# A change to a kernel

A Trainium2 kernel in raw Bass. Each change is traced through the code before it is run; then its result is given, and at the end why.

## The inputs

The reference program's inputs, by name, type and shape:

~~~text
L0_attn_input_states: float32 [2, 512, 512]
L0_attn_in_proj_w: float32 [18560, 512]
L0_attn_conv_w: float32 [10240, 1, 4]
L0_attn_conv_b: float32 [10240]
L0_attn_dt_bias: float32 [128]
L0_attn_A_log: float32 [128]
L0_attn_D: float32 [128]
L0_attn_norm_w: float32 [8192]
L0_attn_out_w: float32 [512, 8192]
L0_ffn_w1: float32 [1376, 512]
L0_ffn_w3: float32 [1376, 512]
L0_ffn_w2: float32 [512, 1376]
L0_ffn_lora_A1: float32 [16, 512]
L0_ffn_lora_B1: float32 [1376, 16]
L0_ffn_lora_A3: float32 [16, 512]
L0_ffn_lora_B3: float32 [1376, 16]
L0_ffn_lora_A2: float32 [16, 1376]
L0_ffn_lora_B2: float32 [512, 16]
~~~

## The kernel

This version passes the check below. Parts that the changes do not touch are left out, as marked.

~~~python
from contextlib import ExitStack
import concourse.bass as bass
from concourse import mybir
F32 = mybir.dt.float32
F32R = mybir.dt.float32r
ALU = mybir.AluOpType
ACT = mybir.ActivationFunctionType
P = 128
BATCH, SEQ, HID = 2, 512, 512
TOK = BATCH * SEQ
KT = HID // P
HEADS, HDIM, GROUPS = 128, 64, 8
GH = HEADS // GROUPS
GCH = GH * HDIM
CT = GCH // P
INTER = HEADS * HDIM
CHUNKS = TOK // P
SEQ_CHUNKS = SEQ // P
TILES = CT + 2
HALVES = TILES * BATCH
TAPS = 4
CONV = INTER + 2 * GROUPS * P
FFN = 1376
FT = -(-FFN // P)
FLAST = FFN - (FT - 1) * P
RANK = 16
LORA_SCALE = 32.0 / 16.0
EPS = 1e-5
QUARTERS = 4
QH = GH // QUARTERS
RING = 2
# ... lines 32 to 38 stand in the diff
FLATE = 3
CB_AT, COPY_AT, SCORES_AT = 8, 11, 13
# ... lines 41 to 47 stand in the diff
NPAR = TILES * TAPS + TILES + CT
CONV_B0 = TILES * TAPS
NORM0 = CONV_B0 + TILES
CUM, DT, ELAST, ECUM = range(4)
def head_u(b):
    return 3 * b + 2
def head_dt(b):
    return 3 * BATCH + (4 + 2 * SEQ_CHUNKS) * b + 3
def head_cum(b):
    return head_dt(b) + 1 + SEQ_CHUNKS
def head_last(b):
    return head_cum(b) + SEQ_CHUNKS
def act_e(b):
    return BATCH + b + 1
def act_sig(b):
    return 2 * BATCH + 1 + b + 1
def act_ln(b):
    return 3 * BATCH + 1 + b + 1
def act_elast(b):
    return 4 * BATCH + 1 + 2 * (b + 1)
ACT_CDEC = act_elast(BATCH - 1) + 1
UP_ORDER = [(0, 0), (1, 0), (0, 1), (1, 1)] + [(m, b) for m in range(2, FT) for b in range(BATCH)]
def up_done(m):
    return UP_ORDER.index((m, BATCH - 1)) + 1
def rows_of(m):
    return P if m < FT - 1 else FLAST
def build(nc, x_in, wx_in, w_in, wdt_in, par_in, dt_bias_in, a_log_in, d_in,
          w1_in, w3_in, w2_in, la_in, lb_in, l2_in, out):
    rows_dram = nc.dram_tensor("cum_scratch", (CHUNKS, HEADS, P), F32, kind="Internal").ap()
    cols_dram = nc.dram_tensor("cols_scratch", (GROUPS, P, 4 * CHUNKS * GH), F32, kind="Internal").ap()
    cdec_dram = nc.dram_tensor("cdec_scratch", (HEADS, CHUNKS), F32, kind="Internal").ap()
    with ExitStack() as ctx:
        def sb(name, shape, dt=F32):
            return ctx.enter_context(nc.sbuf_tensor(name, shape, dt))
        def sem(name):
            return ctx.enter_context(nc.semaphore(name))
        x_h, x_l = sb("x_h", [P, KT, TOK], F32R), sb("x_l", [P, KT, TOK], F32R)
        wg_h, wg_l = sb("wg_h", [P, KT, GCH], F32R), sb("wg_l", [P, KT, GCH], F32R)
        ow_h, ow_l = sb("ow_h", [P, CT, HID], F32R), sb("ow_l", [P, CT, HID], F32R)
        wx_h, wx_l = sb("wx_h", [P, RING, PIECE], F32R), sb("wx_l", [P, RING, PIECE], F32R)
        gT_h, gT_l = sb("gT_h", [P, CT, P], F32R), sb("gT_l", [P, CT, P], F32R)
        raw = sb("raw", [P, 2 * RING, PIECE])
        raw_x, raw_w = raw[:, 0:RING, :], raw[:, RING:2 * RING, :]
        par = sb("par", [P, NPAR])
        acc = sb("acc", [P, CHUNKS, HID])
        ident = sb("ident", [P, P])
        causal = sb("causal", [P, P])
        minus_half = sb("minus_half", [P, 1])
        one = sb("one", [P, 1])
        cdecT = sb("cdecT", [P, CHUNKS])
        eps = sb("eps", [P, 1])
        stats = sb("stats", [P, CHUNKS, 6])
        moments = sb("moments", [P, CHUNKS, 2])
        inv_std = sb("inv_std", [P, CHUNKS])
        dt_bias = sb("dt_bias", [P, 1])
        a_log = sb("a_log", [P, 1])
        a_pos = sb("a_pos", [P, 1])
        x_ch = sb("x_ch", [P, CT, TOK])
        bcT = sb("bcT", [P, 2, TOK])
        cols = sb("cols", [P, 4, CHUNKS, GH])
        cdec = sb("cdec", [P, GH, CHUNKS])
        d_row = sb("d_row", [P, GH])
        cum0 = sb("cum0", [P, GH])
        decay = sb("decay", [P, GH, P])
        skip = sb("skip", [P, 2, GCH])
        xdt = sb("xdt", [P, 2, GCH])
        xw = sb("xw", [P, GCH])
        b_tok = sb("b_tok", [P, 2, P])
        cb = sb("cb", [P, 2, P])
        sg = sb("sg", [P, GCH])
        y = sb("y", [P, GCH])
        state = sb("state", [P, GCH])
        ssq = sb("ssq", [P, 2])
        mean_sq = sb("mean_sq", [P, 2])
        rstd = sb("rstd", [P, 2])
# ... lines 123 to 136 left out
        absz = lnp = decay[:, 0:8, :].rearrange("p h t -> p (h t)")
        expz = fix = decay[:, 8:16, :].rearrange("p h t -> p (h t)")
# ... lines 139 to 148 left out
        lora = decay[:, :, :].rearrange("p h t -> p (h t)")
# ... lines 150 to 157 left out
        bank = [ctx.enter_context(nc.psum_tensor(f"bank{i}", [P, 512], F32)) for i in range(8)]
        proj, xt, yb, cbb, ob = bank[0:2], bank[2:4], bank[4:6], bank[6], bank[7]
        conv_bank = proj + yb
        dt_bank = (cbb, ob)
        low_bank = yb
        def norm_bank(k, c):
            return (xt + yb)[c % 4] if k == 0 else cbb if c < CHUNKS - 1 else yb[1]
# ... lines 165 to 170 left out
        decay_loaded = [sem(f"decay_loaded{q}") for q in range(QUARTERS)]
# ... lines 172 to 174 left out
        cum0_loaded = sem("cum0_loaded")
# ... lines 176 to 181 left out
        pool_step = sem("pool_step")
# ... lines 183 to 187 left out
        xnT_psum = sem("xnT_psum")
        x_h_ready = sem("x_h_ready")
        x_l_ready = sem("x_l_ready")
        dt_psum = sem("dt_psum")
        act_head = sem("act_head")
        dve_head = sem("dve_head")
        cols_psum = sem("cols_psum")
        cols_out = sem("cols_out")
        wx_h_ready = sem("wx_h_ready")
        wx_l_ready = sem("wx_l_ready")
        w_h_ready = sem("w_h_ready")
        w_l_ready = sem("w_l_ready")
        ow_scaled = sem("ow_scaled")
        proj_ready = sem("proj_ready")
        tap_ready = sem("tap_ready")
        tap_step = sem("tap_step")
        conv_ready = sem("conv_ready")
        x_ready = sem("x_ready")
        xt_ready = sem("xt_ready")
        cb_psum = sem("cb_psum")
        x_copied = sem("x_copied")
        skip_ready = sem("skip_ready")
        xdt_ready = sem("xdt_ready")
# ... lines 211 to 218 stand in the diff
        z_psum = sem("z_psum")
        st_psum = sem("st_psum")
        gate_psum = sem("gate_psum")
        sg_ready = sem("sg_ready")
        y_sum = sem("y_sum")
        z_ready = sem("z_ready")
        y_total = sem("y_total")
        g_ready = sem("g_ready")
        sq_ready = sem("sq_ready")
        mean_ready = sem("mean_ready")
        rstd_ready = sem("rstd_ready")
        state_decayed = sem("state_decayed")
        state_ready = sem("state_ready")
        gT_psum = sem("gT_psum")
        gT_h_ready = sem("gT_h_ready")
        gT_l_ready = sem("gT_l_ready")
        o_psum = sem("o_psum")
        acc_ready = sem("acc_ready")
        la_h_ready = sem("la_h_ready")
        la_l_ready = sem("la_l_ready")
        lb_scaled = sem("lb_scaled")
        lb_h_ready = sem("lb_h_ready")
        lb_l_ready = sem("lb_l_ready")
# ... lines 242 to 271 left out
        def spread(ap, n):
            return ap.unsqueeze(2).broadcast_to([ap.shape[0], ap.shape[1], n])
        def cum_col(c, h):
            return cum0[:, h:h + 1] if c % CHUNKS == 0 else cols[:, CUM, c, h:h + 1]
# ... lines 276 to 282 left out
        def _(sp):
# ... lines 284 to 289 left out
            def load_cols(g):
                sp.dma_start(cols[:, :, :, :].rearrange("p k c h -> p (k c h)"), cols_dram[g]).then_inc(cols_loaded, 16)
                rows = cdec_dram.rearrange("(g h) c -> g (h c)", g=GROUPS)[g]
                sp.dma_start(cdec[:, :, :].rearrange("p h c -> p (h c)"),
                             rows.unsqueeze(0).broadcast_to([P, GH * CHUNKS])).then_inc(cols_loaded, 16)
                sp.dma_start(d_row[:, :], d_in[g].unsqueeze(0).broadcast_to([P, GH])).then_inc(cols_loaded, 16)
            def load_cum0(g):
                sp.dma_start(cum0[:, :], cols_dram[g, :, 0:GH]).then_inc(cum0_loaded, 16)
# ... lines 298 to 301 left out
            def load_decay(g, c, q):
                rows = rows_dram[c].rearrange("(n h) t -> n (h t)", h=QH)[g * QUARTERS + q]
                sp.dma_start(decay[:, q * QH:(q + 1) * QH, :].rearrange("p h t -> p (h t)"),
                             rows.unsqueeze(0).broadcast_to([P, QH * P])).then_inc(decay_loaded[q], 16)
# ... lines 306 to 330 left out
            def load_f(p):
                n = KT * rows_of(p // 2)
                src = (w1_in, w3_in)[p % 2][:, (p // 2) * PIECE:(p // 2) * PIECE + n]
                sp.dma_start(raw[:, p % FRAW, 0:n], src).then_inc(f_loaded[p % FRAW], 16)
            def scan(g, following):
# ... lines 336 to 350 left out
                for c in range(CHUNKS):
                    for q in range(QUARTERS):
                        sp.wait_ge(y_psum, (g * CHUNKS + c) * QUARTERS + q + 1)
# ... lines 354 to 370 left out
            for t in range(TILES):
                stream(0, t)
                if t == 4:
# ... lines 374 to 381 left out
                    for q in range(QUARTERS):
                        load_decay(0, 0, q)
                if t >= TILES - 4:
                    k = t - TILES + 4
                    for b in range(BATCH):
                        n = k * BATCH + b
                        sp.wait_ge(cols_out, n + 1)
                        dst = cols_dram.rearrange("g p (k b n) -> p g k b n", k=4, b=BATCH)[:, :, k, b, :]
                        sp.dma_start(dst, colsT[n % 4].rearrange("p (g n) -> p g n", g=GROUPS)).then_inc(cols_stored[n % 4], 16)
# ... lines 391 to 394 left out
            with sp.Fori(0, GROUPS - 1) as g:
                scan(g, g + 1)
                for t in range(TILES):
                    stream(g + 1, t)
            scan(GROUPS - 1, None)
            sp.dma_start(lora[:, 0:LA_COLS], la_in).then_inc(lora_loaded, 16)
            sp.dma_start(lb_raw, lb_in).then_inc(lora_loaded, 16)
            sp.wait_ge(g_ready, GROUPS * CHUNKS)
            sp.wait_ge(sq_ready, GROUPS * CHUNKS)
            sp.wait_ge(gT_psum, GROUPS * CHUNKS * 2)
            sp.dma_start(b2T, l2_in[:, 0:HID]).then_inc(lora2_loaded, 16)
            sp.dma_start(skip[0:RANK, 1, :], l2_in[:, HID:HID + GCH]).then_inc(lora2_loaded, 16)
            sp.dma_start(y[0:RANK, 0:FFN - GCH], l2_in[:, HID + GCH:HID + FFN]).then_inc(lora2_loaded, 16)
            for m in range(FT):
                sp.dma_start(w2_raw[m][0:rows_of(m), :], w2_in[0:rows_of(m), m, :]).then_inc(w2_loaded[m], 16)
            for p in range(FRAW, 2 * FT):
                sp.wait_ge(fw_l_ready, p - FRAW + 1)
                load_f(p)
            out_t = out.rearrange("(c p) n -> c p n", p=P)
            for c in range(CHUNKS):
                sp.wait_ge(result_ready, c + 1)
                sp.dma_start(out_t[c], acc[:, c, :]).then_inc(out_stored, 16)
            sp.wait_ge(out_stored, 16 * CHUNKS)
        @block.gpsimd
        def _(pool):
            pool.memset(ident[:, :], 0.0).then_inc(pool_step, 1)
            pool.memset(causal[:, :], 1.0).then_inc(pool_step, 1)
            pool.memset(one[:, :], 1.0).then_inc(pool_step, 1)
            pool.memset(minus_half[:, :], -0.5).then_inc(pool_step, 1)
            pool.memset(eps[:, :], EPS).then_inc(pool_step, 1)
            pool.wait_ge(pool_step, 5)
            pool.affine_select(out=ident[:, :], in_=ident[:, :], compare_op=ALU.not_equal, fill=1.0, base=0,
                               pattern=[[-1, P]], channel_multiplier=1).then_inc(const_ready, 1)
            pool.affine_select(out=causal[:, :], in_=causal[:, :], compare_op=ALU.is_ge, fill=0.0, base=0,
                               pattern=[[1, P]], channel_multiplier=-1).then_inc(const_ready, 1)
            def norm_inverse(k, c):
                n = k * CHUNKS + c
                pool.wait_ge(moments_ready, n + 1)
                pool.tensor_tensor(inv_std[:, c:c + 1], moments[:, c, 1:2], eps[:, :], ALU.add).then_inc(var_ready, 1)
                pool.wait_ge(var_ready, n + 1)
                pool.tensor_tensor(inv_std[:, c:c + 1], inv_std[:, c:c + 1], minus_half[:, :], ALU.pow).then_inc(inv_ready, 1)
            def wx_low(g, t):
                pool.wait_ge(wx_h_ready, g * TILES + t + 2)
                s = wx_slot(t)
                pool.tensor_tensor(wx_l[:, s, :], raw_x[:, s, :], wx_h[:, s, :].bitcast(F32),
                                   ALU.subtract).then_inc(wx_l_ready, 1)
            def w_low(g, w):
                pool.wait_ge(w_h_ready, g * WPIECES + w + 1)
                if w >= GATE_PIECES:
                    n = NORM0 + w - GATE_PIECES
                    pool.tensor_tensor(w_raw[w], w_raw[w], par[:, n:n + 1].broadcast_to([P, PIECE]),
                                       ALU.mult).then_inc(ow_scaled, 1)
                    pool.wait_ge(ow_scaled, g * CT + w - GATE_PIECES + 1)
                dst, src = w_part(w, wg_l, ow_l), w_part(w, wg_h, ow_h)
                pool.tensor_tensor(dst, w_raw[w], src.bitcast(F32), ALU.subtract).then_inc(w_l_ready, 1)
            def skip_of(g, c):
                pool.wait_ge(x_copied, g * CHUNKS + c + 1)
                s = per_head(skip[:, c % 2, :])
                pool.tensor_tensor(s, s, spread(d_row[:, :], HDIM), ALU.mult).then_inc(skip_ready, 1)
            for c in range(CHUNKS):
                norm_inverse(0, c)
                if c == 5:
                    wx_low(0, -1)
            wx_low(0, 0)
            wx_low(0, 1)
            def weights(g):
                pool.wait_ge(par_loaded, g * 16 + 16)
                for n in range(HALVES):
                    if n % BATCH == 1 and n // BATCH + RING < TILES:
                        wx_low(g, n // BATCH + RING)
                    if n in W_AT:
                        w_low(g, W_AT.index(n))
            def fw_low(p):
                n = KT * rows_of(p // 2)
                pool.wait_ge(fw_h_ready, p + 1)
                pool.tensor_tensor(fw_l[:, p % FSPLIT, 0:n], raw[:, p % FRAW, 0:n], fw_h[:, p % FSPLIT, 0:n].bitcast(F32),
                                   ALU.subtract).then_inc(fw_l_ready, 1)
            def scan(g, last):
                pool.wait_ge(cols_loaded, g * 48 + 48)
                skip_of(g, 0)
                for c in range(CHUNKS):
                    if c + 1 < CHUNKS:
                        skip_of(g, c + 1)
                    pool.wait_ge(sq_ready, g * CHUNKS + c + 1)
                    if c >= 2:
                        pool.wait_ge(acc_ready, g * CHUNKS + c - 1)
                    pool.tensor_tensor(mean_sq[:, c % 2:c % 2 + 1], ssq[:, c % 2:c % 2 + 1], eps[:, :],
                                       ALU.add).then_inc(mean_ready, 1)
                    pool.wait_ge(mean_ready, g * CHUNKS + c + 1)
                    pool.tensor_tensor(rstd[:, c % 2:c % 2 + 1], mean_sq[:, c % 2:c % 2 + 1], minus_half[:, :],
                                       ALU.pow).then_inc(rstd_ready, 1)
                    if last and c > 0:
                        norm_inverse(1, c - 1)
                    if last and c == CHUNKS - 2:
                        fw_low(0)
                        fw_low(1)
                    if not last and c >= CHUNKS - RING:
                        wx_low(g, TILES + c - CHUNKS + RING)
            weights(0)
            with pool.Fori(0, GROUPS - 1) as g:
                scan(g, False)
                weights(g + 1)
            scan(GROUPS - 1, True)
            pool.wait_ge(la_h_ready, 1)
            pool.tensor_tensor(la_l, la_raw, la_h.bitcast(F32), ALU.subtract).then_inc(la_l_ready, 1)
            fw_low(2)
            fw_low(3)
            norm_inverse(1, CHUNKS - 1)
            pool.wait_ge(inv_ready, 2 * CHUNKS)
            pool.wait_ge(lb_h_ready, FT)
            for m in range(FT):
                mid = slice(2 * RANK, 4 * RANK)
                pool.tensor_tensor(lb[m][mid, :], lb_raw[mid, m * P:m * P + rows_of(m)], lb[m][mid, :].bitcast(F32),
                                   ALU.subtract).then_inc(lb_l_ready, 1)
            pool.wait_ge(lb_l_ready, FT)
            for p in range(FRAW, 2 * FT):
                fw_low(p)
            for m in range(FT):
                r, s = rows_of(m), (2 * FT + m) % FSPLIT
                pool.wait_ge(w2_h_ready, m + 1)
                pool.tensor_tensor(fw_l[0:r, s, :], w2_raw[m][0:r, :], fw_h[0:r, s, :].bitcast(F32),
                                   ALU.subtract).then_inc(w2_l_ready, 1)
        @block.scalar
        def _(act):
            def norm_high(k, c):
                act.wait_ge(xnT_psum, k * CHUNKS + c + 1)
                act.activation(x_h[:, :, tok(c)], norm_bank(k, c)[:, :].rearrange("p (k t) -> p k t", k=KT),
                               ACT.Copy).then_inc(x_h_ready, 1)
            def wx_high(g, t):
# ... lines 524 to 532 left out
                act.activation(wx_h[:, s, :], raw_x[:, s, :], ACT.Copy).then_inc(wx_h_ready, 1)
            def w_high(g, w):
                act.wait_ge(w_loaded[w], g * 16 + 16)
                if w < GATE_PIECES:
                    last = act.activation(w_part(w, wg_h, ow_h), w_raw[w], ACT.Copy)
                else:
                    n = NORM0 + w - GATE_PIECES
                    last = act.activation(w_part(w, wg_h, ow_h), w_raw[w], ACT.Copy, scale=par[:, n:n + 1])
# ... lines 541 to 547 left out
            for b in range(BATCH):
                act.wait_ge(dt_psum, b + 1)
                act.activation(absz[:, seq(b)], dt_bank[b][:, :], ACT.Abs, bias=dt_bias[:, :]).then_inc(act_head, 1)
            for b in range(BATCH):
                act.wait_ge(act_head, b + 1)
                act.activation(expz[:, seq(b)], absz[:, seq(b)], ACT.Exp, scale=-1.0).then_inc(act_head, 1)
            act.activation(a_pos[:, :], a_log[:, :], ACT.Exp).then_inc(act_head, 1)
            wx_high(0, 1)
            for b in range(BATCH):
                act.activation(sigz[:, seq(b)], absz[:, seq(b)], ACT.Sigmoid).then_inc(act_head, 1)
            def head(n):
                if n == LN_AT:
                    act.wait_ge(act_head, act_sig(BATCH - 1))
                    for b in range(BATCH):
                        act.wait_ge(dve_head, head_u(b))
                        act.activation(lnp[:, seq(b)], onep[:, seq(b)], ACT.Ln).then_inc(act_head, 1)
                if n in ECUM_AT:
                    b = ECUM_AT.index(n)
                    act.wait_ge(dve_head, head_last(b))
                    act.activation(ecumT[:, seq(b)], ncumT[:, seq(b)], ACT.Exp, scale=-1.0).then_inc(act_head, 1)
                    act.activation(elastT[:, seq(b)], fix[:, seq(b)], ACT.Exp).then_inc(act_head, 1)
                    if b == BATCH - 1:
                        act.activation(cdecT[:, :], ncumT.rearrange("p (c t) -> p c t", c=CHUNKS)[:, :, P - 1], ACT.Exp,
                                       scale=-1.0).then_inc(act_head, 1)
                if n in COLS_AT:
                    k = COLS_AT.index(n)
                    if k == 0:
                        act.wait_ge(w_l_ready, RING + 4)
                    for b in range(BATCH):
                        m = k * BATCH + b
                        act.wait_ge(cols_psum, m + 1)
                        if m >= 4:
                            act.wait_ge(cols_stored[m % 4], 16)
# ... lines 581 to 590 stand in the diff
                if n >= 4:
                    act.wait_ge(x_ready, g * HALVES + n - 3)
                act.wait_ge(proj_ready, g * HALVES + n + 1)
                act.activation(conv[:, n % 4, :], conv_bank[n % 4][:, :], ACT.Identity,
                               bias=par[:, CONV_B0 + t:CONV_B0 + t + 1],
                               scale=par[:, t * TAPS + TAPS - 1:t * TAPS + TAPS]).then_inc(tap_ready, 1)
            def silu_of(g, n):
                t, b = n // BATCH, n % BATCH
                act.wait_ge(conv_ready, g * HALVES + n + 1)
                dst = bcT[:, t, :] if t < 2 else x_ch[:, t - 2, :]
                act.activation(dst[:, seq(b)], conv[:, n % 4, :], ACT.Silu).then_inc(x_ready, 1)
            def copy_x(g, c):
                if c >= 2:
                    act.wait_ge(y_sum, g * CHUNKS + c - 1)
                act.wait_ge(xdt_ready, g * CHUNKS + c + 1)
                for h in range(2):
                    last = act.activation(skip[:, c % 2, half(h)], xt[h][:, :], ACT.Copy)
                last.then_inc(x_copied, 1)
            def copy_b(g, c):
# ... lines 610 to 629 stand in the diff
                    act.wait_ge(sq_ready, g * CHUNKS + c)
                act.wait_ge(gate_psum, g * CHUNKS + c + 1)
                for h in range(2):
                    last = act.activation(sg[:, half(h)], proj[h][:, :], ACT.Silu)
                last.then_inc(sg_ready, 1)
            def gT_high(g, c):
                for h in range(2):
                    act.wait_ge(gT_psum, (g * CHUNKS + c) * 2 + h + 1)
                    act.activation(gT_h[:, h * 4:h * 4 + 4, :], yb[h][:, :].rearrange("p (k t) -> p k t", k=4),
                                   ACT.Copy).then_inc(gT_h_ready, 1)
            def fw_high(p):
                n = KT * rows_of(p // 2)
                act.wait_ge(f_loaded[p % FRAW], 16 * (p // FRAW) + 16)
                if p == 0:
                    act.wait_ge(gate_psum, GROUPS * CHUNKS)
                if p == FSPLIT - 1:
                    act.wait_ge(low_psum, 2 * BATCH - 2)
                if p >= FSPLIT:
                    act.wait_ge(h_psum, up_done((p - FSPLIT) // 2))
                act.activation(fw_h[:, p % FSPLIT, 0:n], raw[:, p % FRAW, 0:n], ACT.Copy).then_inc(fw_h_ready, 1)
            def convolve(g, beside=None):
                act.wait_ge(par_loaded, g * 16 + 16)
                for n in range(HALVES + SILU_LAG):
                    if n < HALVES:
                        tap_of(g, n)
                    if n >= SILU_LAG:
                        silu_of(g, n - SILU_LAG)
                    if n < HALVES and n % BATCH == 1 and n // BATCH + RING < TILES:
                        wx_high(g, n // BATCH + RING)
                    if n in W_AT:
                        w_high(g, W_AT.index(n))
                    if n == COPY_AT:
                        copy_b(g, 0)
                    if n == HALVES - 1:
                        act.wait_ge(cols_loaded, g * 48 + 48)
                    if beside:
                        beside(n)
                act.wait_ge(w_l_ready, g * WPIECES + WPIECES)
                gate_of(g, 0)
                copy_x(g, 0)
            def square(g, c):
                act.wait_ge(g_ready, g * CHUNKS + c + 1)
                if c >= 2:
                    act.wait_ge(mean_ready, g * CHUNKS + c - 1)
                act.activation(sg[:, :], y[:, :], ACT.Square, scale=GCH ** -0.5,
                               accum_out=ssq[:, c % 2:c % 2 + 1]).then_inc(sq_ready, 1)
            def scan(g, last):
                for c in range(CHUNKS):
# ... lines 678 to 685 stand in the diff
                    if last and c > 1:
                        norm_high(1, c - 2)
                    if not last and c >= CHUNKS - RING:
                        wx_high(g, TILES + c - CHUNKS + RING)
                    if c + 1 < CHUNKS or not last:
                        exp_of(g, c + 1)
                    if c == 0:
                        square(g, c)
                    if c + 1 < CHUNKS:
                        gate_of(g, c + 1)
                    if last and c == CHUNKS - 2:
                        fw_high(0)
                        fw_high(1)
            convolve(0, head)
            with act.Fori(0, GROUPS - 1) as g:
                scan(g, False)
                convolve(g + 1)
            scan(GROUPS - 1, True)
            act.wait_ge(lora_loaded, 32)
            act.activation(la_h, la_raw, ACT.Copy).then_inc(la_h_ready, 1)
            act.activation(lb_raw, lb_raw, ACT.Copy, scale=LORA_SCALE).then_inc(lb_scaled, 1)
            def hid_high(m):
                r = rows_of(m)
# ... lines 709 to 711 left out
                act.activation(hid_h[0:r, m % FHID, :], hidden[m][0:r, :], ACT.Copy).then_inc(hid_h_ready, 1)
            def w2_high(m):
# ... lines 714 to 719 left out
                act.activation(fw_h[0:r, p % FSPLIT, :], w2_raw[m][0:r, :], ACT.Copy).then_inc(w2_h_ready, 1)
# ... lines 721 to 725 left out
            for m in range(FT):
                act.activation(lb[m], lb_raw[:, m * P:m * P + rows_of(m)], ACT.Copy).then_inc(lb_h_ready, 1)
            act.wait_ge(lora2_loaded, 48)
            act.activation(b2T, b2T, ACT.Copy, scale=LORA_SCALE).then_inc(b2_scaled, 1)
            def low_high(b):
                act.wait_ge(low_psum, b + 1)
                for k in range(2):
                    act.activation(low[k][:, seq(b)], low_bank[b][0:STACK, :], ACT.Copy,
                                   scale=masks[0:STACK, k:k + 1]).then_inc(low_h_ready, 1)
# ... lines 735 to 759 left out
        def _(dve):
# ... lines 761 to 769 left out
            def norm_apply(k, c):
# ... lines 771 to 774 left out
                dve.tensor_scalar(xn(k, c), acc[:, c, :].rearrange("p (k t) -> p k t", k=KT), moments[:, c, 0:1],
                                  inv_std[:, c:c + 1], ALU.subtract, ALU.mult).then_inc(xn_ready, 1)
# ... lines 777 to 794 left out
            for b in range(BATCH):
                v = seq(b)
                dve.wait_ge(act_head, act_e(b))
                step(dve.tensor_scalar(dtT[:, v], dt_bank[b][:, :], dt_bias[:, :], 0.0, ALU.add, ALU.max))
                n = step(dve.tensor_scalar(onep[:, v], expz[:, v], 1.0, None, ALU.add))
                assert n == head_u(b)
                after(n)
                step(dve.scalar_tensor_tensor(out=fix[:, v], in0=onep[:, v], scalar=-1.0, in1=expz[:, v],
                                              op0=ALU.add, op1=ALU.subtract))
            def head(t):
                if t in DT_AT:
                    b = DT_AT.index(t)
                    v = seq(b)
                    dve.wait_ge(const_ready, 2)
                    dve.wait_ge(act_head, act_ln(b))
                    after(3 * (b + 1))
                    after(step(dve.tensor_tensor(fix[:, v], fix[:, v], sigz[:, v], ALU.mult)))
                    after(step(dve.tensor_tensor(fix[:, v], lnp[:, v], fix[:, v], ALU.subtract)))
                    n = step(dve.tensor_tensor(dtT[:, v], dtT[:, v], fix[:, v], ALU.add))
                    assert n == head_dt(b)
                    after(n)
                    after(step(dve.tensor_scalar(dA[:, v], dtT[:, v], a_pos[:, :], None, ALU.mult)))
                    for c in range(b * SEQ_CHUNKS, (b + 1) * SEQ_CHUNKS):
                        n = step(dve.tensor_tensor_scan(ncumT[:, tok(c)], one[:, :].broadcast_to([P, P]), dA[:, tok(c)],
                                                        0.0, ALU.mult, ALU.add))
                    assert n == head_cum(b)
                    after(n)
                    for c in range(b * SEQ_CHUNKS, (b + 1) * SEQ_CHUNKS):
# ... lines 823 to 831 stand in the diff
                    last = dve.tensor_tensor(per_head(xdt[:, c % 2, half(h)]), per_head(xt[h][:, :]),
                                             spread(cols[:, DT, c, h * 8:h * 8 + 8], HDIM), ALU.mult)
                last.then_inc(xdt_ready, 1)
            def prepare_xw(g, c):
                if c % SEQ_CHUNKS == SEQ_CHUNKS - 1:
                    return
                dve.wait_ge(xdt_ready, g * CHUNKS + c + 1)
                if n_state(c) > 0:
                    dve.wait_ge(st_psum, g * NSTATE + n_state(c))
                last = dve.tensor_tensor(per_head(xw[:, :]), per_head(xdt[:, c % 2, :]),
                                         spread(cols[:, ELAST, c, :], HDIM), ALU.mult)
                last.then_inc(xw_ready, 1)
# ... lines 844 to 865 stand in the diff
                dve.wait_ge(z_psum, g * NINTER + n_inter(c) + 1)
                for h in range(2):
                    last = dve.tensor_tensor(per_head(proj[h][:, :]), per_head(proj[h][:, :]),
                                             spread(cols[:, ECUM, c, h * 8:h * 8 + 8], HDIM), ALU.mult)
                last.then_inc(z_ready, 1)
            def combine(g, c):
                dve.wait_ge(skip_ready, g * CHUNKS + c + 1)
                if c > 0:
                    dve.wait_ge(sq_ready, g * CHUNKS + c)
                    dve.wait_ge(gT_psum, (g * CHUNKS + c) * 2)
                for h in range(2):
                    dve.wait_ge(y_psum, (g * CHUNKS + c) * QUARTERS + (h + 1) * (QUARTERS // 2))
                    last = dve.tensor_tensor(y[:, half(h)], yb[h][:, :], skip[:, c % 2, half(h)], ALU.add)
                last.then_inc(y_sum, 1)
                scale_across(g, c)
                fade_state(g, c)
                dve.wait_ge(y_sum, g * CHUNKS + c + 1)
                if c % SEQ_CHUNKS > 0:
                    dve.wait_ge(z_ready, g * NINTER + n_inter(c) + 1)
                    for h in range(2):
                        last = dve.tensor_tensor(y[:, half(h)], y[:, half(h)], proj[h][:, :], ALU.add)
                    last.then_inc(y_total, 1)
                    dve.wait_ge(y_total, g * NINTER + n_inter(c) + 1)
                dve.wait_ge(sg_ready, g * CHUNKS + c + 1)
                dve.tensor_tensor(y[:, :], y[:, :], sg[:, :], ALU.mult).then_inc(g_ready, 1)
            def fade_state(g, c):
# ... lines 892 to 895 left out
                dve.tensor_tensor(per_head(state[:, :]), per_head(state[:, :]), spread(cdec[:, :, c], HDIM),
                                  ALU.mult).then_inc(state_decayed, 1)
            def advance_state(g, c):
# ... lines 899 to 904 left out
                for h in range(2):
                    if fade:
                        last = dve.tensor_tensor(state[:, half(h)], state[:, half(h)], xt[h][:, :], ALU.add)
# ... lines 908 to 910 left out
            def accumulate(g, c):
                dve.wait_ge(o_psum, g * CHUNKS + c + 1)
                dve.wait_ge(rstd_ready, g * CHUNKS + c + 1)
                dve.scalar_tensor_tensor(out=acc[:, c, :], in0=ob[:, :], scalar=rstd[:, c % 2:c % 2 + 1], in1=acc[:, c, :],
                                         op0=ALU.mult, op1=ALU.add).then_inc(acc_ready, 1)
# ... lines 916 to 921 left out
            def convolve(g, scores_tile, beside=None):
                for t in range(TILES):
# ... lines 924 to 926 left out
                    for s, b in order:
                        n = t * BATCH + b
                        w = par[:, t * TAPS + TAPS - 1 - s:t * TAPS + TAPS - s]
                        if s == 1:
                            dve.wait_ge(tap_ready, g * HALVES + n + 1)
                        else:
                            before = sum(1 for q in order[:order.index((s - 1, b)) + 1] if q[0] < TAPS - 1)
                            dve.wait_ge(tap_step, (g * TILES + t) * (BATCH * (TAPS - 2)) + before)
                        dve.scalar_tensor_tensor(out=conv[:, n % 4, s:], in0=conv_bank[n % 4][:, 0:SEQ - s], scalar=w,
                                                 in1=conv[:, n % 4, s:], op0=ALU.mult, op1=ALU.add
                                                 ).then_inc(conv_ready if s == TAPS - 1 else tap_step, 1)
                    if t == CB_AT // BATCH:
                        prepare_cb(g, 0)
                    if beside:
                        beside(t)
                    if t == scores_tile:
                        prepare_scores(g, 0)
                dve.wait_ge(w_l_ready, g * WPIECES + WPIECES)
                dve.wait_ge(cols_loaded, g * 48 + 48)
                prepare_x(g, 0)
                prepare_xw(g, 0)
            def scan(g, last):
                for c in range(CHUNKS):
# ... lines 950 to 962 stand in the diff
                    if 0 < c < CHUNKS - 1:
                        prepare_xw(g, c + 1)
                    if c > 0:
                        accumulate(g, c - 1)
                        if last:
                            norm_moments(1, c - 1)
                    if c + 1 < CHUNKS:
                        prepare_scores(g, c + 1)
                    if c == 0:
                        prepare_xw(g, c + 1)
                    if last and c > 0:
                        norm_apply(1, c - 1)
                accumulate(g, CHUNKS - 1)
            convolve(0, SCORES_TILE, head)
            with dve.Fori(0, GROUPS - 1) as g:
                scan(g, False)
                convolve(g + 1, SCORES_AT // BATCH)
            scan(GROUPS - 1, True)
            def low_low(b):
                bot = slice(4 * RANK, STACK)
                dve.wait_ge(low_h_ready, b * 2 + 2)
                for k in range(2):
                    dve.scalar_tensor_tensor(out=low[k][bot, seq(b)], in0=low_bank[b][bot, :], scalar=masks[bot, k:k + 1],
                                             in1=low[k][bot, seq(b)].bitcast(F32), op0=ALU.mult,
# ... lines 987 to 992 left out
            def merge(m):
# ... lines 994 to 997 left out
                dve.tensor_tensor(w, w, (cbb, ob)[m % 2][0:r, :], ALU.add).then_inc(merged, 1)
# ... lines 999 to 1003 left out
            for n, (t, b) in enumerate(UP_ORDER):
# ... lines 1005 to 1008 left out
                dve.tensor_tensor(hidden[t][0:r, seq(b)], xt[n % 2][0:r, :], silu1[0:r, n % 2, :],
                                  ALU.mult).then_inc(hidden_ready, 1)
# ... lines 1011 to 1017 left out
            for c in range(CHUNKS):
                dve.wait_ge(f_psum, c + 1)
                dve.tensor_tensor(acc[:, c, :], bank[c][:, :], acc[:, c, :], ALU.add).then_inc(result_ready, 1)
        @block.tensor
        def _(pe):
            def split_product(dst, terms, more=False):
                for k, (wh, wl, xh, xl) in enumerate(terms):
                    pe.matmul(dst, wh, xh, start=(k == 0), stop=False)
                    pe.matmul(dst, wh, xl, start=False, stop=False)
                    last = pe.matmul(dst, wl, xh, start=False, stop=(k == len(terms) - 1 and not more))
# ... lines 1028 to 1035 left out
            def wx_product(dst, t, b):
                s = wx_slot(t)
                return split_product(dst, [(wx_h[:, s, tok(q)], wx_l[:, s, tok(q)], x_h[:, q, seq(b)], x_l[:, q, seq(b)])
# ... lines 1039 to 1048 left out
            def turn_cols(n):
# ... lines 1050 to 1053 left out
                for b in range(BATCH):
                    m = k * BATCH + b
                    if m >= 2:
                        pe.wait_ge(cols_out, m - 1)
# ... lines 1058 to 1084 left out
            def match(g, c):
# ... lines 1086 to 1089 left out
                pe.matmul(cbb[:, 0:P], bcT[:, 0, tok(c)], bcT[:, 1, tok(c)], start=True, stop=True)
                pe.transpose(cbb[:, P:2 * P], bcT[:, 0, tok(c)], ident[:, :]).then_inc(cb_psum, 1)
            def inside(g, c):
# ... lines 1093 to 1097 left out
                for h in range(GH):
                    if h % QH == 0:
                        pe.wait_ge(score_ready, (g * CHUNKS + c) * QUARTERS + h // QH + 1)
                    last = pe.matmul(yb[h // 8][:, (h % 8) * HDIM:(h % 8 + 1) * HDIM], decay[:, h, :],
                                     xdt[:, c % 2, h * HDIM:(h + 1) * HDIM], start=True, stop=True)
                    if h % QH == QH - 1:
# ... lines 1104 to 1142 left out
            def convolve(g, first, beside=None):
                for n in range(first, HALVES):
# ... lines 1145 to 1188 left out
            def second_lora(m):
                if m >= 2:
                    pe.wait_ge(merged, m - 1)
                pe.matmul((cbb, ob)[m % 2][0:rows_of(m), :], a2[m], b2T, start=True, stop=True).then_inc(lora_psum, 1)
            def up(n):
# ... lines 1194 to 1198 left out
                for dst, s in ((proj[n % 2], 2 * t % FSPLIT), (xt[n % 2], (2 * t + 1) % FSPLIT)):
                    split_product(dst[0:r, :], [
                        (fw_h[:, s, q * r:(q + 1) * r], fw_l[:, s, q * r:(q + 1) * r], x_h[:, q, seq(b)], x_l[:, q, seq(b)])
                        for q in range(KT)], more=True)
            def up_lora(n):
                t, b = UP_ORDER[n]
                for k, dst in enumerate((proj[n % 2], xt[n % 2])):
                    last = pe.matmul(dst[0:rows_of(t), :], lb[t], low[k][:, seq(b)], start=False, stop=True)
# ... lines 1207 to 1313 left out
~~~

## The check

Each version is built for the chip and then run in the instruction-level simulator with its race detector on. The run must end, and the outputs must be finite and agree with the reference within bounds. A version can fail by a data race, a semaphore race, a deadlock, NaN or inf, wrong values, a read of memory that it has not written, or a refusal by the build. The simulator fills memory that was never written with NaN and refuses most reads of bytes that still belong to an earlier tile.

## Change 1, to the kernel above

~~~diff
--- before.py
+++ after.py
@@ -32,7 +32,6 @@
 PIECE = KT * P
 GATE_PIECES = KT * GCH // PIECE
 WPIECES = GATE_PIECES + CT
-QV = 2
 FRAW = 4
 FSPLIT = 8
 FHID = 4
@@ -41,7 +40,7 @@
 SILU_LAG = 3
 EARLY = 2
 LN_AT, ECUM_AT, TURN_COLS_AT, COLS_AT, FIRST_GAPS_AT = 1, (5, 7), (8, 10, 12, 14), (9, 11, 13, 15), 14
-DT_AT, GAPS_TILE, SCORES_TILE = (1, 2), 6, 8
+DT_AT, SCORES_TILE = (1, 2), 8
 W_AT = [w for w in range(GATE_PIECES)] + [GATE_PIECES + w * 3 // 2 for w in range(CT)]
 STACK = 3 * 2 * RANK
 LA_COLS = KT * STACK + 2
@@ -211,8 +210,6 @@
         xw_ready = sem("xw_ready")
         b_tok_ready = sem("b_tok_ready")
         cb_ready = sem("cb_ready")
-        gap_dve = sem("gap_dve")
-        gap_act = sem("gap_act")
         exp_ready = sem("exp_ready")
         score_ready = sem("score_ready")
         y_psum = sem("y_psum")
@@ -581,10 +578,9 @@
                         src = xt[b][:, :].rearrange("p (c g h) -> p g c h", c=SEQ_CHUNKS, g=GROUPS)
                         dst = colsT[m % 4].rearrange("p (g c h) -> p g c h", g=GROUPS, c=SEQ_CHUNKS)
                         if m == 0:
-                            act.activation(cum0[:, :], src[:, 0, 0, :], ACT.Copy, scale=-1.0)
-                        act.activation(dst, src, ACT.Copy, scale=-1.0 if k == CUM else 1.0).then_inc(cols_out, 1)
+                            act.activation(cum0[:, :], src[:, 0, 0, :], ACT.Copy)
+                        act.activation(dst, src, ACT.Copy).then_inc(cols_out, 1)
                 if n == FIRST_GAPS_AT:
-                    gaps_of(0, 0)
                     exp_of(0, 0)
             def tap_of(g, n):
                 t = n // BATCH
@@ -610,20 +606,14 @@
                 act.wait_ge(cb_psum, g * CHUNKS + c + 1)
                 act.wait_ge(cb_ready, g * CHUNKS + c + 1)
                 act.activation(b_tok[:, c % 2, :], cbb[:, P:2 * P], ACT.Copy).then_inc(b_tok_ready, 1)
-            def gaps_of(g, c):
+            def exp_of(g, c):
                 if c == CHUNKS:
                     act.wait_ge(cum0_loaded, g * 16 + 16)
                 for q in range(QUARTERS):
                     act.wait_ge(decay_loaded[q], g * (16 * CHUNKS) + 16 * c + 16)
-                    for h in range(q * QH + QV, (q + 1) * QH):
-                        last = act.activation(decay[:, h, :], decay[:, h, :], ACT.Relu, bias=cum_col(c, h))
-                    last.then_inc(gap_act, 1)
-            def exp_of(g, c):
-                for q in range(QUARTERS):
-                    act.wait_ge(gap_act, (g * CHUNKS + c) * QUARTERS + q + 1)
-                    act.wait_ge(gap_dve, (g * CHUNKS + c) * QUARTERS + q + 1)
-                    d = decay[:, q * QH:(q + 1) * QH, :]
-                    act.activation(d, d, ACT.Exp, scale=-1.0).then_inc(exp_ready, 1)
+                    for h in range(q * QH, (q + 1) * QH):
+                        last = act.activation(decay[:, h, :], decay[:, h, :], ACT.Exp, bias=cum_col(c, h), scale=-1.0)
+                    last.then_inc(exp_ready, 1)
             def gate_of(g, c):
                 if c > 0:
                     act.wait_ge(g_ready, g * CHUNKS + c)
@@ -678,8 +668,6 @@
                     if c + 1 < CHUNKS:
                         copy_x(g, c + 1)
                         copy_b(g, c + 1)
-                    if c + 1 < CHUNKS or not last:
-                        gaps_of(g, c + 1)
                     if c > 0:
                         square(g, c)
                     gT_high(g, c)
@@ -823,9 +811,6 @@
                         n = step(dve.tensor_scalar(fix[:, tok(c)], ncumT[:, tok(c)], ncumT[:, c * P + P - 1:c * P + P],
                                                    None, ALU.subtract))
                     assert n == head_last(b)
-                if t == GAPS_TILE:
-                    dve.wait_ge(cols_out, 1)
-                    prepare_gaps(0, 0)
             def prepare_x(g, c):
                 dve.wait_ge(xt_ready, g * CHUNKS + c + 1)
                 for h in range(2):
@@ -844,22 +829,13 @@
             def prepare_cb(g, c):
                 dve.wait_ge(cb_psum, g * CHUNKS + c + 1)
                 dve.tensor_tensor(cb[:, c % 2, :], cbb[:, 0:P], causal[:, :], ALU.mult).then_inc(cb_ready, 1)
-            def prepare_gaps(g, c):
-                if c == CHUNKS:
-                    dve.wait_ge(cum0_loaded, g * 16 + 16)
-                for q in range(QUARTERS):
-                    dve.wait_ge(decay_loaded[q], g * (16 * CHUNKS) + 16 * c + 16)
-                    for h in range(q * QH, q * QH + QV):
-                        last = dve.tensor_scalar(decay[:, h, :], decay[:, h, :], cum_col(c, h), 0.0,
-                                                 ALU.add, ALU.max)
-                    last.then_inc(gap_dve, 1)
             def prepare_scores(g, c):
                 dve.wait_ge(cb_ready, g * CHUNKS + c + 1)
                 for q in range(QUARTERS):
                     dve.wait_ge(exp_ready, (g * CHUNKS + c) * QUARTERS + q + 1)
                     d = decay[:, q * QH:(q + 1) * QH, :]
-                    dve.tensor_tensor(d, d, cb[:, c % 2, :].unsqueeze(1).broadcast_to([P, QH, P]),
-                                      ALU.mult).then_inc(score_ready, 1)
+                    dve.scalar_tensor_tensor(out=d, in0=d, scalar=1.0, in1=cb[:, c % 2, :].unsqueeze(1).broadcast_to([P, QH, P]),
+                                             op0=ALU.min, op1=ALU.mult).then_inc(score_ready, 1)
             def scale_across(g, c):
                 if c % SEQ_CHUNKS == 0:
                     return
@@ -950,13 +926,8 @@
                     if c + 1 < CHUNKS:
                         prepare_x(g, c + 1)
                         prepare_cb(g, c + 1)
-                    ahead = c + 1 < CHUNKS or not last
                     combine(g, c)
-                    if c == 0:
-                        prepare_gaps(g, c + 1)
                     advance_state(g, c)
-                    if c > 0 and ahead:
-                        prepare_gaps(g, c + 1)
                     gT_low(g, c)
                     if last and c > 1:
                         norm_low(1, c - 2)
~~~

### Trace

1. The diff, hunk by hunk.
   - `QV` and `GAPS_TILE` go: Python constants only.
   - Semaphores `gap_dve` and `gap_act` go.
   - Head on ACT: `cum0` and `colsT` are copied without the -1.0 scale for `CUM`; `gaps_of(0, 0)` goes, `exp_of(0, 0)` stays at n == 14.
   - `gaps_of` and `exp_of` merge: per head, `ACT.Exp` in place on `decay[:, h, :]` with `bias=cum_col(c, h), scale=-1.0`; one `exp_ready` per quarter.
   - ACT `scan`: the `gaps_of(g, c + 1)` call goes.
   - DVE head and `scan`: the `prepare_gaps` calls go, with the waits on `cols_out`, `decay_loaded` and `cum0_loaded`.
   - `prepare_scores`: `tensor_tensor` mult becomes `scalar_tensor_tensor`, min with 1.0, then mult by `cb`.

2. Does the sign still match? Old: relu(row + cum_col), then exp of its negative, with cum_col = -1 times the transposed `CUM`. `dA` is `dtT * a_pos` with `a_pos` an Exp, so `ncumT` is a non-negative running sum, and `ecumT` is exp(-ncumT). The old code is therefore exp(-max(ncum_t - ncum_s, 0)). The new bias is +ncum_s and the input is scaled by -1: exp(ncum_s - ncum_t). The Trainium skill's ScalarE page gives func(scale * in + bias), so the formula holds. Since exp is monotone, min(exp(v), 1) equals exp(min(v, 0)). At t = s the affine yields 0 and the result is about 1. `cum0` for later groups is loaded from `cols_dram[g, :, 0:GH]`, that is k = `CUM` = 0, c = 0, and is now positive too. The only printed reader of `cols[:, CUM]` is `cum_col`, and its only remaining caller is `exp_of`. Signs agree.

3. Can the masked half overflow? For t < s the exponent is ncum_s - ncum_t > 0, and `decay` may become large or +inf. The next reader is `op0=ALU.min` with 1.0, which takes inf to 1, before `op1` multiplies by `cb`, which `causal` zeroed there. So inf times 0 never forms. No NaN arises provided the row and bias are finite, and they are. Whether inf occurs at all depends on input magnitudes: a sum over 127 tokens must pass about 88. The stated check requires finite outputs, and the clamp keeps the overflow out of them. A residual doubt remains over a checker that rejects a transient inf.

4. Is the new DVE instruction legal? in0 and out are the same `decay` quarter `[128, 4, 128]`, in1 is `cb` broadcast over 4 heads, all fp32 SBUF from partition 0; scalar is an immediate. The elementwise in-place walk matches. Two SBUF inputs share a quadrant, so the Vector-engine hazard for differing quadrants does not arise. The ACT operand `cum_col` is a `[128, 1]` bias from SBUF, with immediate scale: ordinary.

5. Is `cum0` complete when ACT reads it as bias at n == 14? It is written at n == 9 with no increment; the following `colsT` copy increments `cols_out`. At n == 13, k = 2, m = 4: `act.wait_ge(cols_stored[m % 4], 16)`. SP issues that store only after `sp.wait_ge(cols_out, n + 1)` with n = 0. ACT is strict FIFO, so `cum0` precedes that increment; the chain cum0, cols_out = 1, store, cols_stored[0] = 16, ACT at 13, exp at 14 closes it.

6. Counts. For g = 0, c = 0 the wait is decay_loaded[q] >= 16; c = 1: 32; c = 7: 128; c = 8 (next group): 144, equal to g = 1, c = 0. `exp_ready` rises 4 per chunk; the DVE waits for (8g + c) * 4 + q + 1: q = 3, c = 0 gives 4; c = 7 gives 32; g = 1, c = 0 gives 33 to 36. The last group runs `exp_of` only to c = 7 under `c + 1 < CHUNKS or not last`. Producer and consumer agree. `last.then_inc` sits on the fourth head of each quarter; FIFO covers the first three.

7. Other inputs of `exp_of`. For c = 1 to 7 it reads `cols`; ACT has passed `cols_loaded >= 48g + 48` at n == HALVES - 1. For c = 8 it waits `cum0_loaded` at 16g + 16 before any read. Reload of `decay` quarter q follows `y_psum` of that quarter, which follows score, which follows exp. The waits before `load_cols` and `load_cum0` are left out; neither names a gap semaphore in the diff, and y_psum of a chunk now implies its bias reads as it did before.

8. What did the removed `gap_dve` wait order for ACT? It told ACT that the DVE had passed `combine(c)`, and for c > 0 `advance_state(c)`. Test the later ACT writes. `gate_of(c + 1)` waits `g_ready` for chunk c itself. `copy_x(c + 2)` waits `y_sum` and `xdt_ready`. `copy_b(c + 2)` overwrites `b_tok` slot c % 2, read by PE for the state of chunk c; it waits `cb_ready` for c + 2, and the DVE's `prepare_cb(c + 2)` comes after `advance_state(c)` in program order, which consumes that state product. In `convolve(g + 1)`, `ow_h` is rewritten from n = 8 on, behind `proj_ready` of that group, with PE matmuls completing in program order. No lost edge is found.

9. What did the removed DVE waits order? DVE no longer touches `cum0` or raw `decay`; in the chunk passes it reaches `decay` only through `exp_ready`, which follows ACT's wait on the DMA. Its `cols` reads (`DT`, `ELAST`, `ECUM`) follow its own `cols_loaded` wait in `convolve`. `cb` slot reuse in `prepare_cb(c + 1)` follows the DVE's own score pass of chunk c - 1. PE's knowledge of DVE through `score_ready` is unchanged, as that increment keeps its place.

10. Deadlock? ACT at n == 14 waits decay_loaded, as `gaps_of` did at the same spot, and no longer waits on the DVE. DVE reaches `prepare_scores` at t = 8 after taps 14 and 15, which ACT issues without needing scores. In `scan`, exp(c + 1) needs the reload after y_psum(c), which PE reaches from scores of chunk c, already issued. The wait moved later and a dependency vanished, so no new cycle forms.

11. Forecast: the riskiest new access is the unclamped exp in the masked half, closed by `op0=ALU.min` ahead of the mult; the riskiest order is `cum0` into the first exp, closed by `cols_stored[m % 4]`. The version is expected to pass, with transient inf the main remaining risk.

Verdict before the run: it passes the check (chance of passing: 77 in 100).

### Result

The version produced NaN or inf.

~~~text
NonfiniteError: dt.float32@decay_set:[[2048, 128], [1, 128]]_acted has 2300 nonfinite elements, 14.0380859375%
~~~

## Trying a fix

Step 3 already found this fault, down to the checker it doubted. The pattern `[[2048, 128], [1, 128]]` is one `decay[:, h, :]` written by the `ACT.Exp`: 2300 of 16384 elements, 14.04%. The bound must therefore precede the Exp; `op0=ALU.min` acts after it.

~~~diff
--- before.py
+++ after.py
@@ -211,4 +211,5 @@
         b_tok_ready = sem("b_tok_ready")
         cb_ready = sem("cb_ready")
+        gap_dve = sem("gap_dve")
         exp_ready = sem("exp_ready")
         score_ready = sem("score_ready")
@@ -612,4 +613,5 @@
                 for q in range(QUARTERS):
                     act.wait_ge(decay_loaded[q], g * (16 * CHUNKS) + 16 * c + 16)
+                    act.wait_ge(gap_dve, (g * CHUNKS + c) * QUARTERS + q + 1)
                     for h in range(q * QH, (q + 1) * QH):
                         last = act.activation(decay[:, h, :], decay[:, h, :], ACT.Exp, bias=cum_col(c, h), scale=-1.0)
@@ -812,4 +814,7 @@
                                                    None, ALU.subtract))
                     assert n == head_last(b)
+                if t == SCORES_TILE - 2:
+                    dve.wait_ge(cols_out, 1)
+                    prepare_gaps(0, 0)
             def prepare_x(g, c):
                 dve.wait_ge(xt_ready, g * CHUNKS + c + 1)
@@ -830,4 +835,13 @@
                 dve.wait_ge(cb_psum, g * CHUNKS + c + 1)
                 dve.tensor_tensor(cb[:, c % 2, :], cbb[:, 0:P], causal[:, :], ALU.mult).then_inc(cb_ready, 1)
+            def prepare_gaps(g, c):
+                if c == CHUNKS:
+                    dve.wait_ge(cum0_loaded, g * 16 + 16)
+                for q in range(QUARTERS):
+                    dve.wait_ge(decay_loaded[q], g * (16 * CHUNKS) + 16 * c + 16)
+                    heads = slice(q * QH, (q + 1) * QH)
+                    d = decay[:, heads, :]
+                    col = cum0[:, heads] if c % CHUNKS == 0 else cols[:, CUM, c, heads]
+                    dve.tensor_tensor(d, d, spread(col, P), ALU.max).then_inc(gap_dve, 1)
             def prepare_scores(g, c):
                 dve.wait_ge(cb_ready, g * CHUNKS + c + 1)
@@ -928,5 +942,9 @@
                         prepare_cb(g, c + 1)
                     combine(g, c)
+                    if c == 0:
+                        prepare_gaps(g, c + 1)
                     advance_state(g, c)
+                    if c > 0 and (c + 1 < CHUNKS or not last):
+                        prepare_gaps(g, c + 1)
                     gT_low(g, c)
                     if last and c > 1:
~~~

Taking the maximum of the row and the same column that serves as bias makes every exponent at most zero, while the causal half keeps its values. ACT still makes one fused Exp pass. `gap_dve` rises four per chunk and ACT waits for exactly that count, at the places where the passing kernel had its gap pass. The remaining risk is an ordering in left-out lines or a second fault behind the first; both look small. Chance of passing: 90 in 100.

The patched version passed the check.

The pass confirms that bounding the Exp's argument first removes the overflow; it was not run on a chip. The patch cures the fault. It gives up part of the change: `gap_dve` and a DVE gap pass return, now over all four heads of each quarter, and ACT waits for the DVE again; the single fused Exp stays. `op0=ALU.min` is left with nothing to bound beyond rounding.

## Why change 1 failed

The deciding rule comes from the message: an activation's own output is tested, not only the kernel's outputs. Before the change, `ACT.Relu` and `ALU.max` held each gap at zero or more, so the Exp never had a positive argument.

On a chip the printed arithmetic suggests no harm: min(inf, 1) is 1, times a `cb` that `causal` made zero. What the exp table returns past its range was not tried on a chip.

The trace in hindsight. Step 3 found the place and closed it wrongly: "The stated check requires finite outputs, and the clamp keeps the overflow out of them." It assumed that only final outputs are tested, although the check lists "NaN or inf" as a failure without limiting it to the outputs; its last sentence, on "a transient inf", named the true risk. The removed clamps stood before the Exp and the new min stands after it; that order was the warning. Its algebra was right: after the min the value is correct.

Step 11 repeated the error by calling the risk closed by `op0=ALU.min`.

Step 10 has a wrong count. With `SCORES_TILE` 8, `prepare_scores` in the first group follows the taps of tile 8, n = 16 and 17, not "taps 14 and 15". Those taps come after `exp_of` on ACT. With change 1 alone the conclusion still stands, since that exp does not wait for the DVE. In the patched version it does, through `gap_dve`, but the DVE's gap pass at tile 6 needs no tap later than n = 13, which ACT issues before that exp.

To carry over. When a clamp moves from before an Exp to after it, bound the Exp's argument over masked elements too. This check refuses a nonfinite result of a single activation even if the next instruction would remove it.
